# A change to a kernel

A Trainium2 kernel in raw Bass. Each change is traced through the code before it is run; then its result is given, and at the end why.

## The inputs

From the reference program:

~~~python
kernel_name = 'mk_vit_tower_cls_d1_tok_img1024_r4_911b40'
~~~

The reference program's inputs, by name, type and shape:

~~~text
x: float32 [32, 3, 256, 256]
cls_tok: float32 [1, 1, 256]
L0_tok_scharr: float32 [2, 1, 3, 3]
L0_attn_W1: float32 [256, 1024]
L0_attn_b1: float32 [1024]
L0_attn_W2: float32 [256, 256]
L0_attn_b2: float32 [256]
L0_attn_gamma: float32 [256]
L0_attn_beta: float32 [256]
L0_ffn_r1_w: float32 [128, 262]
L0_ffn_r1_b: float32 [128]
L0_ffn_r2_w: float32 [32, 128]
L0_ffn_w_up: float32 [32, 1024, 256]
L0_ffn_w_down: float32 [32, 256, 512]
L0_ffn_a_up: float32 [16, 256, 256]
L0_ffn_a_down: float32 [16, 256, 128]
~~~

## The kernel

This version passes the check below. Parts that the changes do not touch are left out, as marked.

~~~python
from contextlib import ExitStack
import numpy as np
import concourse.bass as bass
from concourse import mybir
P = 128
C3 = 3
D = 256
R = 256
S = R + 1
H = 16
DH = D // H
NE = 32
# ... lines 13 to 17 left out
SLOTS = 384
ROW = 259
LN_EPS = 1e-5
GRAY = (0.2989, 0.587, 0.114)
CAP_FACTOR = 1.25
OOB = 1 << 20
GW = 260
HB = 36
GSZ = GW * (R - 32 + HB)
GTOT = -(-2 * GSZ // P) * P
AW = R + 2
# ... lines 29 to 52 left out
def constants(nb):
    c = np.zeros((P, NC_), np.float32)
    p = np.arange(P)
    c[:, CI:CI + 128] = np.eye(128)
    for dy in range(3):
        for r in range(32):
            c[[HB * dx + r + dy for dx in range(3)], CSH + dy * 32 + r] = 1
# ... lines 60 to 74 left out
    c[:, CIE:CIE + 32] = np.arange(32) - 64
    c[:, CSB] = e * SLOTS - 1 - OOB
# ... lines 77 to 85 left out
    c[:, CEM:CEM + 96] = (nb * S + S + p)[:, None] + np.tile(np.arange(3) * P, NE)[None, :]
    c[:, CIO:CIO + 128] = np.arange(128)
# ... lines 88 to 95 left out
def build(nc, x, cls_rows, w1, b1uv, b1qk, w2, b2, gb, taps, r1w, r1s, r1m, r1b, r2w, wexp, consts, out,
          NB=32, CAP=321):
    f32, f32r, bf16, i32 = mybir.dt.float32, mybir.dt.float32r, mybir.dt.bfloat16, mybir.dt.int32
    ALU, ACT, AX = mybir.AluOpType, mybir.ActivationFunctionType, mybir.AxisListType
    NT = 2 * NB
    NTOK = NB * S
# ... lines 102 to 104 left out
    with ctx:
        names = set()
        def sb(name, shape, dt=f32):
            return ctx.enter_context(nc.sbuf_tensor(name, shape, dt))
        def sem(name):
            assert name not in names
            names.add(name)
            return ctx.enter_context(nc.semaphore(name))
        def dram(name, shape, dt=f32):
            return nc.dram_tensor(name, shape, dt, kind="Internal").ap()
        token_rows = dram("token_rows", [NTOK + SLOTS, ROW])
        pre_dram = dram("pre_dram", [NB, P, R])
        gray_dram = dram("gray_dram", [GTOT])
# ... lines 118 to 126 left out
        def s1(name, shape, dt=f32):
            return ph1.enter_context(nc.sbuf_tensor(name, shape, dt))
# ... lines 129 to 132 left out
        band = s1("band", [3 * HB, 2, 32])
# ... lines 134 to 138 left out
        cls_s = [s1(f"cls_s{i}", [64, R], f32r) for i in range(2)]
# ... lines 140 to 143 left out
        halo = [s1(f"halo{i}", [3 * HB, 8, R]) for i in range(2)]
# ... lines 145 to 152 left out
        sq = s1("sq", [P, 2, 2])
        ps_all = ctx.enter_context(nc.psum_tensor("ps_s", [P, 2, 2, 2, D], f32))
        ps_s = [ps_all[:, i] for i in range(2)]
        ps_av = [ctx.enter_context(nc.psum_tensor(f"ps_av{i}", [P, 512], f32)) for i in range(2)]
        ps_f = [ctx.enter_context(nc.psum_tensor(f"ps_f{i}", [P, 512], f32)) for i in range(2)]
        def wait(eng, s, value):
            if isinstance(value, int) and value <= 0:
                return
            eng.wait_ge(s, value)
        def mm3(o, lhs, rhs, first, last):
            lh, ll = lhs
            rh, rl = rhs
# ... lines 165 to 170 stand in the diff
        w2f = stage[:, 2048:2560].rearrange("p (k n) -> p k n", k=2)
        r1f = stage[:, 2560:2816].rearrange("p (k n) -> p k n", k=2)
        tapf = stage[0:3 * HB, 2816:2822]
        gbf = stage[:, 2834:2838]
        b2f = stage[:, 2840:3096]
        betaf = stage[:, 3096:3352].rearrange("p (k n) -> p k n", k=2)
        w2g = stage[:, 3352:3864].rearrange("p (k n) -> p k n", k=2)
        clsf = stage[:, 4248:4504]
        clsn = stage[:, 4504:4760]
        clst = stage[:, 4760:5016].rearrange("p (k n) -> p k n", k=2)
        qkcf = stage[:, 5016:5144].rearrange("p (m n) -> p m n", m=4)
        vcf = stage[:, 5656:6168]
        sccf = stage[:, 6168:6184]
        r1stf = stage[0:96, 6184:6312]
# ... lines 185 to 191 stand in the diff
                (cst[:, :], consts), (w1f, w1.rearrange("(k p) n -> p k n", p=P)), (w2f, w2.rearrange("(k p) n -> p k n", p=P)),
                (r1f, r1w.rearrange("(k p) n -> p k n", p=P)), (r1mf, r1m), (tapf, taps), (gbf, gb), (b2f, b2), (clsf, cls_rows),
                (b1uv_sb[:, :], b1uv), (b1qk_sb[:, :], b1qk), (r1b_c[:, :], r1b), (r2w_sb[:, :], r2w),
            ]
            @block.sync
# ... lines 197 to 210 stand in the diff
                nc.gpsimd.memset(r1stf, 0.0).then_inc(su_pool, 1)
                nc.gpsimd.memset(stw[:, :, :], 0.0)
                nc.gpsimd.memset(stats8[:, :, :], 0.0)
                nc.gpsimd.memset(n05[:, 0:2], -0.5)
                nc.gpsimd.memset(n05[:, 2:6], 0.5)
                nc.gpsimd.memset(cw[:, :, :], 0.0)
                nc.gpsimd.memset(vcf, 0.0).then_inc(su_pool, 1)
                pool.wait_ge(su_dve, 3)
                pool.wait_ge(su_pool, 2)
                nc.gpsimd.tensor_tensor(rs["z"][:, 0:1], ve["z"][:, 0:1], n05[:, 0:1], ALU.pow).then_inc(su_pool, 1)
            @block.vector
            def _(dve):
                tally = [0]
                def link(ins):
# ... lines 225 to 232 stand in the diff
                link(nc.vector.tensor_copy(w1s[:, 0, :, :], w1f))
                dve.wait_ge(su_pool, 3)
                link(nc.vector.tensor_scalar(clsn, clsf, mv["z"][:, 0, 0:1], rs["z"][:, 0:1], ALU.subtract, ALU.mult))
                for kt in range(2):
                    nc.vector.scalar_tensor_tensor(r1f[:, kt, :], r1mf, 1.0 / D, r1f[:, kt, :], ALU.mult, ALU.add)
# ... lines 238 to 243 stand in the diff
                nc.vector.tensor_tensor(w2s[:, 1, :, :], w2g, w2s[:, 0, :, :].bitcast(f32), ALU.subtract)
                for dy in range(3):
                    for f in range(2):
                        shift = cst[0:3 * HB, CSH + 32 * dy:CSH + 32 * dy + 32]
                        tap = tapf[:, f * 3 + dy:f * 3 + dy + 1]
                        if dy == 0:
                            last = nc.vector.tensor_scalar(band[:, f, :], shift, tap, None, ALU.mult)
                        else:
# ... lines 252 to 259 stand in the diff
                dve.wait_ge(su_act, 1)
                dve.wait_ge(su_pool, 2)
                for t in range(2):
                    nc.vector.memset(ps_av[t][:, :], 0.0)
                for a in range(2):
                    nc.vector.tensor_scalar(cw[:, a, :], cst[:, CMK:CMK + 32], qkcf[:, 2 + a, 0:1], None, ALU.mult)
                    nc.vector.tensor_scalar(cw[:, 2 + a, 0:8], cst[:, CQM:CQM + 8], qkcf[:, a, 0:1], None, ALU.mult)
                    nc.vector.tensor_scalar(bk4[:, 2 * a:2 * a + 2], b1qk_sb[:, 2:4], cst[:, CE2 + a:CE2 + a + 1], None, ALU.mult)
                link(nc.vector.tensor_tensor(
                    vcf[0:64, :].rearrange("p (e c x) -> p e c x", e=2, c=8)[:, :, :, 0:DH],
                    cst[0:64, CMV:CMV + 512].rearrange("p (e c x) -> p e c x", e=2, c=8)[:, :, :, 0:DH],
# ... lines 271 to 273 left out
                dve.wait_ge(r1s_loaded, 48)
                link(nc.vector.tensor_scalar(r1stf, r1stf, cst[0:96, CRS:CRS + 1], None, ALU.mult))
                link(nc.vector.tensor_copy(r1st[:, :], r1stf))
                nc.vector.scalar_tensor_tensor(r1st[:, :], r1st[:, :].bitcast(f32), cst[0:96, CM2:CM2 + 1], r1stf, ALU.mult, ALU.add)
                dve.wait_ge(su_act, 2)
                link(nc.vector.tensor_tensor(ccv[0:32, :].rearrange("p (h d) -> p h d", d=DH),
                                             uvc[0:32, 256:512].rearrange("p (h d) -> p h d", d=DH),
                                             sccf[0:32, :].unsqueeze(2).to_broadcast([32, H, DH]), ALU.mult))
            @block.tensor
            def _(pe):
                pe.wait_ge(su_dve, 5)
# ... lines 285 to 291 stand in the diff
                                                clst[:, kt, 0:32], start=kt == 0, stop=kt == 1)
                last.then_inc(su_pe, 1)
                for kt in range(2):
                    nc.tensor.matmul(ps_f[1][:, :], clst[:, kt, :], w1f[:, kt, 0:512], start=kt == 0, stop=kt == 1)
                for kt in range(2):
                    last = nc.tensor.matmul(ps_av[0][:, 0:256], betaf[:, kt, :], w2f[:, kt, :], start=kt == 0, stop=kt == 1)
                last.then_inc(su_pe, 1)
                pe.wait_ge(su_dve, 14)
                for a in range(2):
                    last = nc.tensor.matmul(ps_av[1][0:32, 8 * a:8 * a + 8], qkcf[:, a, :], cw[:, a, 0:8], start=True, stop=True)
# ... lines 302 to 318 stand in the diff
        h0b = [h0b_all[:, i] for i in range(4)]
        xn = s1("xn", [P, 2, D])
        xt = s1("xt", [P, 2, 2, D], f32r)
        q2 = [s1(f"q2{i}", [P, 2, D]) for i in range(2)]
        k2 = [s1(f"k2{i}", [P, 2, 2, D]) for i in range(2)]
        uv_all = s1("uv", [P, 2, 2, 512])
        uv = [uv_all[:, i] for i in range(2)]
        at = s1("at", [P, 4, 4, 2, AW])
        clf = s1("clf", [P, R])
        avs = s1("avs", [P, 4, AW])
        y = s1("y", [P, 2, D])
        z = s1("z", [P, 2, D])
        zt = s1("zt", [P, 2, 2, D], f32r)
        h2 = s1("h2", [P, 2, D])
        xf = s1("xf", [P, 2, D])
# ... lines 334 to 341 stand in the diff
        clt_ps, clt_out = sem("clt_ps"), sem("clt_out")
        cls_kept, avt_ps, y_done = (sem(n) for n in ("cls_kept", "avt_ps", "y_done"))
        stat_z, ve_z, rs_z, z_done, zt_ps, zt_hi, zt_done, w2_ps, h2_done, h2_out = (sem(n) for n in ("stat_z", "ve_z", "rs_z", "z_done", "zt_ps", "zt_hi", "zt_done", "w2_ps", "h2_done", "h2_out"))
        stat_h, ve_h, rs_h, xf_done, xf_out, axf_done = (sem(n) for n in ("stat_h", "ve_h", "rs_h", "xf_done", "xf_out", "axf_done"))
        ratio_a, ratio, sq_root, mins, st_raw, st_hi, st_done, st_ps, xft_ps, xft_hi, xft_done, stt_done, r1_ps, pre_done = (sem(n) for n in ("ratio_a", "ratio", "sq_root", "mins", "st_raw", "st_hi", "st_done", "st_ps", "xft_ps", "xft_hi", "xft_done", "stt_done", "r1_ps", "pre_done"))
        pre_out = sem("pre_out")
# ... lines 348 to 353 stand in the diff
        UNITS = ["B0", "A0", "E", "D0", "D1", "G0", "B1", "D2", "A1", "D3", "B2", "B3", "B4", "D4"]
        LAG = {"E": 0, "G": -2, "D": -1, "B": 1, "A": 2}
        READ = {"B0": (xt_done, 1, 1), "E": (cls_act, 1, 1), "D0": (y_done, 2, 1), "D1": (y_done, 2, 2),
                "A0": (abs_done, 2, 1), "G0": (pre_done, 1, 1), "B1": (qk_act, 2, 1), "D2": (zt_done, 1, 1),
                "B2": (qk_act, 2, 2), "A1": (abs_done, 2, 2), "D3": (h2_done, 1, 1),
                "B3": (uv_sum, 2, 1), "B4": (uv_sum, 2, 2), "D4": (xft_done, 1, 1)}
        def bank_free(pe, n, unit):
            k = UNITS.index(unit) - 2
            for _ in range(14):
                step, u = (n, UNITS[k]) if k >= 0 else (n - 1, UNITS[k + 14])
                m = step + LAG[u[0]]
                if has(m):
                    s, per, ev = READ[u]
                    pe.wait_ge(s, m * per + ev)
                    return
                k -= 2
                if k < -14:
                    return
        def bank(unit):
            return ps_f[UNITS.index(unit) % 2]
        images = ExitStack()
        block = images.enter_context(nc.Block())
        @block.tensor
        def _(pe):
            def conv(n, r, m, hf, unit):
                if hf == 0:
                    pe.wait_ge(halo_loaded, 48 * (m + 1))
                bank_free(pe, n, unit)
                for f in range(2):
                    for j in range(4):
                        last = nc.tensor.matmul(bank(unit)[32 * j:32 * j + 32, 256 * f:256 * f + 256], band[:, f, :],
                                                halo[r % 2][:, 4 * hf + j, :], start=True, stop=True)
                last.then_inc(conv_done, 1)
            def transposes(n, unit, src, ready, value, done):
                pe.wait_ge(ready, value)
                bank_free(pe, n, unit)
                for hf in range(2):
                    for kt in range(2):
                        last = nc.tensor.transpose(bank(unit)[:, kt * 256 + hf * 128:kt * 256 + hf * 128 + 128],
                                                   src[:, hf, kt * 128:kt * 128 + 128], ident)
                last.then_inc(done, 1)
# ... lines 395 to 412 left out
            def cls_scores(n, r, m):
                bank_free(pe, n, "E")
                for a in range(2):
                    nc.tensor.matmul(bank("E")[32 * a:32 * a + 32, 0:R], cw[:, a, :], q2[r % 2][:, a, :], start=True, stop=True)
                for e in range(2):
                    for a in range(2):
                        last = nc.tensor.matmul(bank("E")[64 + 32 * a:96 + 32 * a, 0:R], cw[:, 2 + a, :], k2[r % 2][:, e, a, :],
# ... lines 420 to 436 left out
            def weighted(n, r, m, t):
# ... lines 438 to 444 left out
                for kt in range(2):
                    for j in range(4):
                        h = 8 * a + 2 * j + e
                        last = nc.tensor.matmul(o[32 * j:32 * j + 16, 0:R + 1], uv[r % 2][:, kt, 256 + h * 16:256 + h * 16 + 16],
                                                at[:, t, j, kt, 0:R + 1], start=kt == 0, stop=kt == 1)
# ... lines 450 to 537 left out
        def _(act):
            def body(n, r):
                a, b, c, d, e, gm = n + 2, n + 1, n, n - 1, n - 2, n + 3
                def silu_scores(t):
                    act.wait_ge(scores, 4 * c + t + 1)
                    wait(act, av_ps, 4 * (c - 1) + t + 1)
                    for i in range(2):
                        nc.scalar.activation(at[:, t, 2 * i:2 * i + 2, :, 0:R].rearrange("p j k q -> p (j k) q"),
                                             ps_s[i][:, :, :, :].rearrange("p j k q -> p (j k) q"), ACT.Silu).then_inc(attn, 1)
                def abs_edges(hf):
                    act.wait_ge(conv_done, 2 * a + hf + 1)
                    wait(act, h0_done, 2 * a + hf - 1)
                    nc.scalar.activation(edge[:, hf, :, :].rearrange("p f q -> p (f q)"), bank(("A0", "A1")[hf])[:, :], ACT.Abs).then_inc(abs_done, 1)
# ... lines 551 to 556 left out
                def silu_k():
                    act.wait_ge(qk_ps, 2 * b + 2)
                    for t in range(2):
                        for par in range(2):
                            last = nc.scalar.activation(k2[(r + 1) % 2][:, par, t, :], bank("B2")[:, 256 * t:256 * t + 256], ACT.Silu,
                                                        bias=bk4[:, 2 * par + t:2 * par + t + 1], scale=cst[:, CE2 + par:CE2 + par + 1])
# ... lines 563 to 568 left out
                def av_copy(t):
# ... lines 570 to 573 left out
                    nc.scalar.activation(avs[:, t, 0:R + 1], ps_av[t % 2][:, 0:R + 1], ACT.Copy).then_inc(av_out, 1)
                def turned_hi(dst, unit, ready, read, free, m, done):
                    act.wait_ge(ready, m + 1)
                    wait(act, read, free)
                    nc.scalar.activation(dst[:, 0, :, :].rearrange("p k t -> p (k t)"), bank(unit)[:, :], ACT.Copy).then_inc(done, 1)
# ... lines 579 to 584 left out
                if has(c):
                    act.wait_ge(cls_ps, c + 1)
                    wait(act, clt_ps, c)
                    wait(act, cls_ready, c)
                    wait(act, avt_ps, 2 * (c - 1))
                    nc.scalar.activation(clf[:, :], bank("E")[:, 0:R], ACT.Silu)
                    nc.scalar.activation(cls_s[r % 2][:, :], bank("E")[0:64, 0:R], ACT.Silu).then_inc(cls_act, 1)
                    silu_scores(1)
                    act.wait_ge(clt_ps, c + 1)
                    wait(act, av_ps, 4 * c)
                    nc.scalar.activation(at[:, :, :, :, R].rearrange("p (e a) j k -> p e a (j k)", a=2),
                                         ps_av[1][:, 320:448].rearrange("p (a e x) -> p e a x", a=2, e=8)[:, 0:2, :, :], ACT.Copy).then_inc(clt_out, 1)
                if has(e):
# ... lines 598 to 608 stand in the diff
                    act.wait_ge(r1_ps, e + 1)
                    wait(act, pre_out, 16 * e)
                    nc.scalar.activation(pre[:, :], bank("G0")[:, 0:256], ACT.Copy).then_inc(pre_done, 1)
                if has(c):
                    av_copy(0)
                if has(d):
                    turned_hi(zt, "D2", zt_ps, w2_ps, d, d, zt_hi)
                if has(c):
                    silu_scores(2)
                if has(a):
                    abs_edges(1)
                if has(c):
# ... lines 621 to 640 left out
        def _(dve):
# ... lines 642 to 659 left out
            def body(n, r):
                a, b, c, d, e, gm = n + 2, n + 1, n, n - 1, n - 2, n + 3
                def edges(hf):
                    dve.wait_ge(abs_done, 2 * a + hf + 1)
                    if hf == 0:
                        wait(dve, h0b_done, a)
                    nc.vector.tensor_tensor(h0[:, hf, :], edge[:, hf, 0, :], edge[:, hf, 1, :], ALU.add).then_inc(h0_done, 1)
# ... lines 667 to 681 left out
                if has(c):
                    dve.wait_ge(cls_act, c + 1)
                    nc.vector.scalar_tensor_tensor(cls_s[r % 2][:, :], cls_s[r % 2][:, :].bitcast(f32), cst[0:64, CLC:CLC + 1], clf[0:64, :],
                                                   ALU.mult, ALU.add).then_inc(cls_ready, 1)
                if has(d):
                    gated(0)
                    gated(1)
                if has(e):
                    dve.wait_ge(st_hi, e + 1)
                    nc.vector.scalar_tensor_tensor(stt[:, :], stt[:, :].bitcast(f32), cst[0:96, CM3:CM3 + 1], bank("G0")[0:96, 256:512],
                                                   ALU.mult, ALU.add).then_inc(stt_done, 1)
# ... lines 693 to 710 stand in the diff
                    dve.wait_ge(h0b_done, d + 1)
                    wait(dve, h2_out, 32 * d)
                    nc.vector.tensor_tensor(h2[:, :, :], bank("D3")[:, :].rearrange("p (a q) -> p a q", a=2), h0b[(r - 1) % 4][:, :, :],
                                            ALU.add).then_inc(h2_done, 1)
                    dve.wait_ge(h2_done, d + 1)
                    norm_stats(h2, "h", bnh, stat_h, ve_h, LN_EPS, d)
                if has(a):
                    edges(1)
                    dve.wait_ge(h0_done, 2 * a + 2)
                    norm_stats(h0, "a", bna, stat_a, ve_a, LN_EPS, a)
                if has(d):
# ... lines 722 to 737 left out
                if has(d):
# ... lines 739 to 745 left out
                    nc.vector.tensor_scalar(stats8[:, :, 1], sq[:, :, 1], (float(D) / (D - 1)) ** 0.5, None, ALU.mult)
                    nc.vector.tensor_scalar(stats8[:, :, 4], sq[:, :, 1], float(D) ** 0.5, None, ALU.mult).then_inc(st_raw, 1)
# ... lines 748 to 751 left out
                if has(c):
                    dve.wait_ge(av_out, 4 * c + 4)
                    mine = clsav[:, :, c] if isinstance(c, int) else clsav[:, :, bass.ds(c, 1)].rearrange("p t o -> p (t o)")
                    nc.vector.tensor_copy(mine, avs[:, :, R]).then_inc(cls_kept, 1)
            steps(dve, body)
        @block.gpsimd
        def _(pool):
# ... lines 759 to 761 left out
            def body(n, r):
# ... lines 763 to 772 left out
                if has(a):
                    pool.wait_ge(h0_done, 2 * a + 2)
                    wait(pool, h2_done, a - 3)
                    nc.gpsimd.tensor_tensor(h0b[(r + 2) % 4][:, :, :], h0[:, :, :],
                                            bias2[:, :].unsqueeze(1).to_broadcast([P, 2, D]), ALU.add).then_inc(h0b_done, 1)
                if has(d):
                    wait(pool, st_raw, d)
                    pool.wait_ge(rs_h, d + 1)
                    nc.gpsimd.tensor_tensor(sq[:, :, 0], mv["h"][:, :, 1], rs["h"][:, :], ALU.mult).then_inc(ratio_a, 1)
                    pool.wait_ge(ratio_a, d + 1)
                    nc.gpsimd.tensor_tensor(sq[:, :, 1], sq[:, :, 0], rs["h"][:, :], ALU.mult).then_inc(ratio, 1)
                    pool.wait_ge(ratio, d + 1)
                    nc.gpsimd.tensor_tensor(sq[:, :, 1], sq[:, :, 1], n05[:, 2:4], ALU.pow).then_inc(sq_root, 1)
# ... lines 786 to 815 stand in the diff
                        sp.dma_start(out[bass.ds(d * S + 1 + 128 * hf, 128), :], h2[:, hf, :]).then_inc(h2_out, 16)
                    sp.wait_ge(xf_done, d + 1)
                    for hf in range(2):
                        sp.dma_start(token_rows[bass.ds(d * S + 1 + 128 * hf, 128), 0:D], xf[:, hf, :]).then_inc(xf_out, 16)
            steps(sp, body)
            sp.wait_ge(h2_out, 32 * NB)
            sp.wait_ge(xf_out, 32 * NB)
            sp.wait_ge(pre_out, 16 * NB)
        images.close()
        def chain(eng, s):
            tally = [0]
            def link(ins, value=None):
                tally[0] += 1
                assert value is None or value == tally[0], (value, tally[0])
                ins.then_inc(s, 1)
                eng.wait_ge(s, tally[0])
# ... lines 832 to 837 left out
        hid_load = [sem(f"hid_load{c}") for c in range(4)]
        hid_act = sem("hid_act")
# ... lines 840 to 843 left out
        cls_load, ct_dve, ct_pe, ct_pool, ct_act, cls_var, cls_out = (sem(n) for n in ("cls_load", "ct_dve", "ct_pe", "ct_pool", "ct_act", "cls_var", "cls_out"))
        B = slice(0, NB)
        clsr = h0[:, 0, :]
        by_image = token_rows[0:NTOK, :].rearrange("(b s) w -> b s w", s=S)
        Z_, ZT_, VH_, XF_, SQ_, ST_, XT_, PRE_ = 6, 8, 11, 12, 16, 20, 23, 24
        @block.sync
        def _(sp):
            sp.dma_start(h0[:, 1, :], cls_rows).then_inc(cls_load, 16)
            for c in range(4):
                sp.dma_start(hid[c][:, 0:TI * P].rearrange("p (m t) -> p m t", t=R),
                             pre_dram[c * JN:(c + 1) * JN].rearrange("m p t -> p m t")).then_inc(hid_load[c], 16)
            sp.wait_ge(ct_dve, VH_)
            sp.dma_start(out[0:NTOK, :].rearrange("(b s) w -> b s w", s=S)[:, 0, :], h2[B, 0, :]).then_inc(cls_out, 16)
# ... lines 857 to 860 left out
        def _(dve):
# ... lines 862 to 878 left out
            zps = ps_f[0][:, 0:256].rearrange("p (k t) -> p k t", k=2)
# ... lines 880 to 882 left out
            link(nc.vector.tensor_tensor(h2[B, 0, :], ps_f[1][B, 0:256], clsr[B, :], ALU.add))
# ... lines 884 to 891 left out
            nc.vector.tensor_scalar(sq[B, 0, 0:1], mv["x"][B, 0, 1:2], float(D) / (D - 1), None, ALU.mult)
# ... lines 893 to 898 left out
            link(nc.vector.tensor_scalar(stats8[B, 0, 4:5], sq[B, 0, 1:2], float(D) ** 0.5, None, ALU.mult))
# ... lines 900 to 909 left out
            link(nc.vector.tensor_copy(pre_cls[:, :], ps_f[1][:, 256:384]), PRE_)
# ... lines 911 to 934 left out
        def _(pe):
# ... lines 936 to 944 left out
            for kt in range(2):
                last = nc.tensor.transpose(ps_f[0][:, 128 * kt:128 * kt + 128], z[:, 0, kt * 128:kt * 128 + 128], ident)
# ... lines 947 to 949 left out
            for kt in range(2):
                last = mm3(ps_f[1][:, 0:256], (zt[:, 0, kt, 0:128], zt[:, 1, kt, 0:128]), (w2s[:, 0, kt, :], w2s[:, 1, kt, :]), kt == 0, kt == 1)
# ... lines 952 to 954 left out
            for kt in range(2):
                last = nc.tensor.transpose(ps_f[0][:, 128 * kt:128 * kt + 128], xf[:, 0, kt * 128:kt * 128 + 128], ident)
# ... lines 957 to 961 left out
            for kt in range(2):
                mm3(ps_f[1][:, 256:384], (r1ws[:, 0, kt, :], r1ws[:, 1, kt, :]), (xft[:, 0, kt, 0:128], xft[:, 1, kt, 0:128]), kt == 0, False)
            nc.tensor.matmul(ps_f[1][:, 256:384], r1st[:, :], stt[:, 0:128], start=False, stop=True).then_inc(ct_pe, 1)
# ... lines 965 to 975 left out
        up_load = [sem("up_load0"), sem("up_load1")]
        down_load = [sem("down_load0"), sem("down_load1")]
        router = ExitStack()
        def s2(name, shape, dt=f32):
            return router.enter_context(nc.sbuf_tensor(name, shape, dt))
# ... lines 981 to 988 left out
        def region(at_, shape, dt=f32):
            n = int(np.prod(shape[1:])) // (2 if dt == bf16 else 1)
# ... lines 991 to 1048 left out
        banks = [ps_av[0], ps_av[1], ps_f[0], ps_f[1]]
# ... lines 1050 to 1061 left out
        rt_dve, d_ready, gap_ready, exp_done, gap_done, meta_ready, score_ready, clsk_ready = (sem(n) for n in (
            "rt_dve", "d_ready", "gap_ready", "exp_done", "gap_done", "meta_ready", "score_ready", "clsk_ready"))
        se_ps, secls_ps, se_act, se_ready, cand_set, counted, signs, totals, cut_set = (sem(n) for n in (
            "se_ps", "secls_ps", "se_act", "se_ready", "cand_set", "counted", "signs", "totals", "cut_set"))
        sign_done, x_act, x_dve, sum_ps, off_step, off_set, v_ready, kept_ready, vt_ps, vcls_ps = (sem(n) for n in (
            "sign_done", "x_act", "x_dve", "sum_ps", "off_step", "off_set", "v_ready", "kept_ready", "vt_ps", "vcls_ps"))
        hot_hi, hip_done, hot_done, inv_ps, meta_out = (sem(n) for n in ("hot_hi", "hip_done", "hot_done", "inv_ps", "meta_out"))
# ... lines 1069 to 1081 left out
        def _(act):
# ... lines 1083 to 1087 left out
            for b in range(2, 4):
                last = nc.scalar.activation(se[:, 2 * b:2 * b + 2, 1:S], banks[b][:, :].rearrange("p (j s) -> p j s", j=2), ACT.Copy)
            last.then_inc(se_act, 1)
            act.wait_ge(se_ready, 1)
            for b in range(BITS - 1):
                act.wait_ge(cand_set, b + 1)
                with nc.allow_low_precision(reason="whole numbers below 2048"):
                    nc.scalar.activation(junk_a, score_a, ACT.Sign, bias=cand[:, 0:1].bitcast(f32), scale=-1.0,
                                         accum_out=tally2[:, 1:2]).then_inc(signs, 1)
            act.wait_ge(cut_set, 1)
            nc.scalar.activation(weighed[:, SCV:CH], score_e[:, SCV:CH], ACT.Sign, bias=cutf[:, 0:1], scale=-1.0).then_inc(sign_done, 1)
            act.wait_ge(sign_done, 1)
            nc.scalar.activation(cand_x[:, SCV:CH], weighed[:, SCV:CH], ACT.Relu, bias=one_c[:, 0:1], scale=-float(LEV - 1),
                                 accum_out=cnt_a[:, 1:2]).then_inc(x_act, 1)
            act.wait_ge(sum_ps, 1)
            nc.scalar.activation(above_n[:, 0:1], ps_s[1][:, 0, 0, 3:4], ACT.Identity, bias=big_c[:, 0:1], scale=1.0 / LEV).then_inc(off_step, 1)
# ... lines 1104 to 1107 left out
            for k in range(2):
                act.wait_ge(hot_hi, k + 1)
                for hf in range(2):
                    o, i = (t[:, 0:NT, 0:H3].rearrange("p (j f c) h -> p f j c h", f=2, c=4)[:, hf] for t in (hi_pt[k], at_hi[k]))
                    nc.scalar.activation(o, i, ACT.Copy, scale=cst[:, CP1 + hf:CP1 + hf + 1])
                nc.scalar.activation(hi_pt[k][:, NT, 0:H3], at_hi[k][:, NT, :], ACT.Copy, scale=0.0).then_inc(hip_done, 1)
        @block.tensor
        def _(pe):
# ... lines 1116 to 1146 left out
            for k in range(2):
                pe.wait_ge(hip_done, k + 1)
                for i, (q0, q1) in enumerate(pieces):
                    pe.wait_ge(hot_done, len(pieces) * k + i + 1)
                    for q in range(q0, q1):
                        last = nc.tensor.matmul(ps_f[0][:, 0:2 * H3], at_lo[k][:, q, :], hi_pt[k][:, q, :],
# ... lines 1153 to 1155 left out
        def _(dve):
            tally = {}
            def link(ins, s=rt_dve):
                tally[s] = tally.get(s, 0) + 1
                ins.then_inc(s, 1)
                dve.wait_ge(s, tally[s])
# ... lines 1162 to 1214 left out
            for b in range(BITS):
# ... lines 1216 to 1223 left out
                if last_b:
                    link(nc.vector.tensor_scalar(takei[:, :], ps_s[1][:, 0, 0, 0:1], float(CAP), 1.0, ALU.is_ge, ALU.mult))
                else:
                    link(nc.vector.tensor_scalar(takef[:, :], ps_s[1][:, 0, 0, 0:1], 2.0, ps_s[1][:, 0, 0, 1:2], ALU.mult, ALU.is_ge))
                if b < 22:
                    link(nc.vector.scalar_tensor_tensor(cand[:, :], takef[:, :], float(bit), base[:, :], ALU.mult, ALU.add), cand_set)
                else:
                    if not last_b:
                        link(nc.vector.tensor_scalar(takei[:, :], takef[:, :], float(bit), None, ALU.mult))
                    link(nc.vector.tensor_tensor(to[0][:, :], base[:, :], takei[:, :], ALU.bitwise_or), to[1])
            link(nc.vector.tensor_scalar(cutf[:, :], cut[:, :].bitcast(f32), TINY, None, ALU.max), cut_set)
            link(nc.vector.tensor_scalar(cand_x[:, 0:SCV], score_e[:, 0:SCV], cutf[:, 0:1], float(LEV - 1), ALU.is_gt, ALU.mult))
# ... lines 1236 to 1264 left out
            link(nc.vector.scalar_tensor_tensor(slot_i[:, :, :], slot1[:, :, :], float(CAP), slot1[:, :, :], ALU.is_le, ALU.mult))
# ... lines 1266 to 1280 left out
            nc.vector.tensor_scalar(vacant[:, :], ps_f[0][:, H3:2 * H3], 0.0, None, ALU.is_equal)
            link(nc.vector.tensor_scalar(source[:, :], ps_f[0][:, H3:2 * H3], float(S), -float(S), ALU.mult, ALU.add))
            nc.vector.tensor_tensor(vacant[:, :], vacant[:, :], cst[:, CEM:CEM + H3], ALU.mult)
            link(nc.vector.tensor_tensor(source[:, :], source[:, :], ps_f[0][:, 0:H3], ALU.add))
            link(nc.vector.tensor_tensor(slot_token[:, :], source[:, :], vacant[:, :], ALU.add))
            link(nc.vector.memset(slot_token[0:1, 0:H3:3], NTOK))
# ... lines 1287 to 1292 left out
        def s3(name, shape, dt=f32):
            return experts.enter_context(nc.sbuf_tensor(name, shape, dt))
# ... lines 1295 to 1305 left out
        xe_load = [sem("xe_load0"), sem("xe_load1")]
        w_hi_up, w_hi_dn, w_lo_up, w_lo_dn, xet_ps, xet_hi, xet_done = (sem(n) for n in ("w_hi_up", "w_hi_dn", "w_lo_up", "w_lo_dn", "xet_ps", "xet_hi", "xet_done"))
        up_ps, gate_act, h_done, h_hi, h_lo, down_ps, ye_done = (sem(n) for n in ("up_ps", "gate_act", "h_done", "h_hi", "h_lo", "down_ps", "ye_done"))
        w_part, w_ready, added, tail_clear = (sem(n) for n in ("w_part", "w_ready", "added", "tail_clear"))
# ... lines 1310 to 1313 left out
        def there(m):
            return not isinstance(m, int) or 0 <= m < NE
# ... lines 1316 to 1325 left out
        def load_count(m, r, per):
            return (m // 2 + 1) * per if isinstance(m, int) else (m + (2 - r)) * (per // 2)
        @block.sync
        def _(sp):
            def load_up(m, r):
                if there(m):
                    if isinstance(m, int) and m == 2:
                        sp.wait_ge(xe_load[0], 16 * ST)
                    wait(sp, w_lo_up, UPP * (m - 1))
                    sp.dma_start(raw[r][:, 0:WDN], wexp[bass.ds(m, 1), :, 0:WDN].rearrange("o p w -> (o p) w")).then_inc(up_load[r], 16)
            def load_down(m, r):
                if there(m):
                    wait(sp, w_lo_dn, DNP * (m - 1))
                    sp.dma_start(raw[r][:, WDN:WCOL], wexp[bass.ds(m, 1), :, WDN:WCOL].rearrange("o p w -> (o p) w")).then_inc(down_load[r], 16)
            def body(n, r):
                if not isinstance(n, int) or n >= 0:
# ... lines 1342 to 1345 left out
        def _(pe):
# ... lines 1347 to 1395 left out
            def turn(m, r):
# ... lines 1397 to 1400 left out
                for kt in range(2):
                    for st, (s0, w) in enumerate(slot_tiles):
                        last = nc.tensor.transpose(ps_f[kt][:, s0:s0 + w], xe[r][0:w, st, kt * 128:kt * 128 + 128], ident[0:w, 0:w])
                    last.then_inc(xet_ps, 1)
            def body(n, r):
# ... lines 1406 to 1408 left out
                if isinstance(n, int) and n == NE:
# ... lines 1410 to 1423 left out
        def _(act):
# ... lines 1425 to 1429 left out
            def split_up(m, r, k, first=False):
                if not there(m) or isinstance(m, int) and m < 2 and not first:
# ... lines 1432 to 1436 left out
                nc.scalar.activation(whi[r][:, lo:hi], raw[r][:, lo:hi], ACT.Copy).then_inc(w_hi_up, 1)
            def split_down(m, r, k):
# ... lines 1439 to 1444 left out
                nc.scalar.activation(whi[r][:, lo:hi], raw[r][:, lo:hi], ACT.Copy).then_inc(w_hi_dn, 1)
            def weigh(m, r, st):
# ... lines 1447 to 1453 left out
                nc.scalar.activation(ye[r][0:w, st, :], ps_av[(ST * r + st) % 2][0:w, 0:D], ACT.Copy,
                                     scale=weight[r][0:w, st:st + 1]).then_inc(ye_done, 1)
            def turned_hi(m, r):
# ... lines 1457 to 1459 left out
                for kt in range(2):
                    act.wait_ge(xet_ps, 2 * m + kt + 1)
                    nc.scalar.activation(xet[r][:, 0, kt, :], ps_f[kt][:, 0:CW], ACT.Copy).then_inc(xet_hi, 1)
            def body(n, r):
                if isinstance(n, int) and n == -1:
# ... lines 1465 to 1492 left out
        def _(dve):
# ... lines 1494 to 1517 left out
            def row_weight(m, r):
                dve.wait_ge(xe_load[r], load_count(m, r, 16 * ST))
                wait(dve, ye_done, ST * (m - 1))
                mine = cst[:, CIO + m:CIO + m + 1] if isinstance(m, int) else cst[:, bass.ds(m + CIO, 1)]
# ... lines 1522 to 1525 left out
            def turned_lo(m, r):
                if not there(m):
                    return
                for kt in range(2):
                    dve.wait_ge(xet_hi, 2 * m + kt + 1)
                    last = nc.vector.tensor_tensor(xet[r][:, 1, kt, :], ps_f[kt][:, 0:CW], xet[r][:, 0, kt, :].bitcast(f32), ALU.subtract)
                last.then_inc(xet_done, 1)
            def up_lo(m, r, k, first=False):
                if there(m) and (first or not isinstance(m, int) or m >= 2):
# ... lines 1535 to 1538 left out
            def body(n, r):
                if isinstance(n, int) and n == -1:
# ... lines 1541 to 1567 left out
        def _(pool):
            last_row = pool.to_reg(NTOK + SLOTS - 1)
            def gather(m):
# ... lines 1571 to 1575 left out
                for st, (s0, w) in enumerate(slot_tiles):
                    nc.gpsimd.indirect_dma_start(
                        out=xe[r][0:w, st, :], out_offset=None, in_=token_rows,
                        in_offset=bass.IndirectOffsetOnAxis(ap=slot_token[0:w, 3 * m + st:3 * m + st + 1], axis=0),
# ... lines 1580 to 1586 left out
            for m in range(NE):
                gather(m + 2)
                wait(pool, added, 16 * ST * m)
                for st, (s0, w) in enumerate(slot_tiles):
                    pool.wait_ge(ye_done, ST * m + st + 1)
                    nc.gpsimd.indirect_dma_start(
                        out=out, out_offset=bass.IndirectOffsetOnAxis(ap=slot_token[0:w, 3 * m + st:3 * m + st + 1], axis=0),
# ... lines 1594 to 1599 left out
def layouts(x, cls_tok, scharr, W1, b1, W2, b2, gamma, beta, r1_w, r1_b, r2_w, w_up, w_down, a_up, a_down):
    def spread(t):
        return np.broadcast_to(t.reshape(1, -1), (P, t.size))
# ... lines 1603 to 1605 left out
    def two(t):
        return np.repeat(t, NE // NG, 0)
    arrays = dict(
# ... lines 1609 to 1613 left out
        gb=np.concatenate([gamma.reshape(2, P).T, beta.reshape(2, P).T], 1),
        taps=np.repeat(scharr.reshape(2, 3, 3).transpose(2, 0, 1).reshape(3, 6), HB, 0), r1w=r1_w.T[0:D], r1s=r1_w.T[D:], r1m=spread(r1_w.T[D]), r1b=r1_b.reshape(HID, 1), r2w=r2_w.T,
        wexp=np.concatenate([k_tiles(w_up), two(k_tiles(a_up)), k_tiles(w_down), two(k_tiles(a_down))], 2),
        consts=constants(x.shape[0]))
    return {k: np.ascontiguousarray(v) for k, v in arrays.items()}
def kernel(x, cls_tok, L0_tok_scharr, L0_attn_W1, L0_attn_b1, L0_attn_W2, L0_attn_b2, L0_attn_gamma, L0_attn_beta,
# ... lines 1620 to 1624 left out
    laid = layouts(*[np.asarray(t) for t in given])
# ... lines 1626 to 1631 left out
    args.append(nc.dram_tensor("out_rows", [nb * S + SLOTS, D], mybir.dt.float32, kind="ExternalOutput").ap())
# ... lines 1633 to 1635 left out
~~~

## The check

Each version is built for the chip and then run in the instruction-level simulator with its race detector on. The run must end, and the outputs must be finite and agree with the reference within bounds. A version can fail by a data race, a semaphore race, a deadlock, NaN or inf, wrong values, a read of memory that it has not written, or a refusal by the build. The simulator fills memory that was never written with NaN and refuses most reads of bytes that still belong to an earlier tile.

## Change 1, to the kernel above

~~~diff
--- before.py
+++ after.py
@@ -165,6 +165,36 @@
             nc.tensor.matmul(o, lh, rh, start=first, stop=False)
             nc.tensor.matmul(o, ll, rh, start=False, stop=False)
             return nc.tensor.matmul(o, lh, rl, start=False, stop=last)
+        xb = s1("xb", [P, 2, C3, D])
+        g = s1("g", [P, 2, D])
+        x_loaded, gray_a, gray_sum, gray_out, halo_loaded = (sem(n) for n in ("x_loaded", "gray_a", "gray_sum", "gray_out", "halo_loaded"))
+        AHEAD = 2
+        def load_x(sp, m):
+            wait(sp, gray_sum, 2 * m)
+            for hf in range(2):
+                sp.dma_start(xb[:, hf, :, :], x[bass.ds(m, 1), :, hf * 128:hf * 128 + 128, :].rearrange(
+                    "o c p w -> p (o c) w")).then_inc(x_loaded, 16)
+        def store_gray(sp, m):
+            sp.wait_ge(gray_sum, 2 * m + 2)
+            sp.dma_start(bass.AP(gray_dram.tensor, (m % 2) * GSZ + GW + 1, [[GW, P], [P * GW, 2], [1, R]]), g[:, :, :]).then_inc(gray_out, 16)
+        def load_halo(sp, m):
+            sp.wait_ge(gray_out, 16 * (m + 1))
+            for dx in range(3):
+                sp.dma_start(halo[m % 2][HB * dx:HB * dx + HB, :, :],
+                             bass.AP(gray_dram.tensor, (m % 2) * GSZ + dx, [[GW, HB], [32 * GW, 8], [1, R]])).then_inc(halo_loaded, 16)
+        def gray_red(act, m):
+            act.wait_ge(x_loaded, 32 * (m + 1))
+            wait(act, gray_out, 16 * m)
+            nc.scalar.activation(g[:, :, :], xb[:, :, 0, :], mybir.ActivationFunctionType.Copy,
+                                 scale=float(np.float32(GRAY[0]) / 2)).then_inc(gray_a, 1)
+        def gray_green(dve, m):
+            dve.wait_ge(gray_a, m + 1)
+            nc.vector.scalar_tensor_tensor(g[:, :, :], xb[:, :, 1, :], float(np.float32(GRAY[1]) / 2), g[:, :, :],
+                                           ALU.mult, ALU.add).then_inc(gray_sum, 1)
+        def gray_blue(dve, m):
+            dve.wait_ge(gray_sum, 2 * m + 1)
+            nc.vector.scalar_tensor_tensor(g[:, :, :], xb[:, :, 2, :], float(np.float32(GRAY[2]) / 2), g[:, :, :],
+                                           ALU.mult, ALU.add).then_inc(gray_sum, 1)
         staging = ExitStack()
         stage = staging.enter_context(nc.sbuf_tensor("stage", [P, 6440], f32))
         w1f = stage[:, 0:2048].rearrange("p (k n) -> p k n", k=2)
@@ -185,7 +215,7 @@
         r1mf = stage[:, 6312:6440]
         zeros = staging.enter_context(nc.sbuf_tensor("zeros", [P, GTOT // P], f32))
         fill = zeros[:, 0:3 * ROW].rearrange("p (n w) -> p n w", w=ROW)
-        loaded, r1s_loaded, filled = sem("loaded"), sem("r1s_loaded"), sem("filled")
+        loaded, r1s_loaded, zeroed, filled, zero_set = (sem(n) for n in ("loaded", "r1s_loaded", "zeroed", "filled", "zero_set"))
         su_dve, su_act, su_pool, su_pe = sem("su_dve"), sem("su_act"), sem("su_pool"), sem("su_pe")
         with nc.Block() as block:
             loads = [
@@ -197,14 +227,22 @@
             def _(sp):
                 for o, i in loads:
                     sp.dma_start(o, i).then_inc(loaded, 16)
-                sp.wait_ge(su_dve, 3)
-                sp.dma_start(token_rows[NTOK:NTOK + SLOTS, :].rearrange("(n p) w -> p n w", p=P), fill[:, :, :]).then_inc(filled, 16)
-                sp.dma_start(out[NTOK:NTOK + SLOTS, :].rearrange("(n p) w -> p n w", p=P), fill[:, :, 0:D]).then_inc(filled, 16)
-                sp.dma_start(gray_dram.rearrange("(p n) -> p n", p=P), zeros[:, :]).then_inc(filled, 16)
-                sp.wait_ge(filled, 48)
+                load_x(sp, 0)
+                sp.wait_ge(zero_set, 1)
+                sp.dma_start(gray_dram.rearrange("(p n) -> p n", p=P), zeros[:, :]).then_inc(zeroed, 16)
                 sp.wait_ge(su_pool, 1)
                 for c in range(3):
                     sp.dma_start(r1stf[32 * c:32 * c + 6, :], r1s).then_inc(r1s_loaded, 16)
+                sp.wait_ge(zeroed, 16)
+                store_gray(sp, 0)
+                load_x(sp, 1)
+                load_halo(sp, 0)
+                sp.dma_start(token_rows[NTOK:NTOK + SLOTS, :].rearrange("(n p) w -> p n w", p=P), fill[:, :, :]).then_inc(filled, 16)
+                sp.dma_start(out[NTOK:NTOK + SLOTS, :].rearrange("(n p) w -> p n w", p=P), fill[:, :, 0:D]).then_inc(filled, 16)
+                store_gray(sp, 1)
+                load_x(sp, 2)
+                load_halo(sp, 1)
+                sp.wait_ge(filled, 32)
                 sp.wait_ge(r1s_loaded, 48)
             @block.gpsimd
             def _(pool):
@@ -225,8 +263,8 @@
                     tally[0] += 1
                     ins.then_inc(su_dve, 1)
                     dve.wait_ge(su_dve, tally[0])
+                nc.vector.memset(zeros[:, :], 0.0).then_inc(zero_set, 1)
                 dve.wait_ge(loaded, 16 * len(loads))
-                nc.vector.memset(zeros[:, :], 0.0)
                 link(nc.vector.bn_stats(bn["z"][:, 0, :], clsf))
                 link(nc.vector.bn_aggr(mv["z"][:, 0, :], bn["z"][:, 0, :]))
                 link(nc.vector.tensor_scalar(ve["z"][:, 0:1], mv["z"][:, 0, 1:2], LN_EPS, None, ALU.add))
@@ -238,6 +276,10 @@
                     nc.vector.tensor_scalar(betaf[:, kt, :], ident, 0.0, gbf[:, 2 + kt:3 + kt], ALU.mult, ALU.add)
                     last = nc.vector.tensor_scalar(w2g[:, kt, :], w2f[:, kt, :], gbf[:, kt:kt + 1], None, ALU.mult)
                 link(last)
+                dve.wait_ge(su_pe, 1)
+                link(nc.vector.tensor_copy(clst, ps_f[0][:, 0:256].rearrange("p (k n) -> p k n", k=2)))
+                gray_green(dve, 0)
+                gray_blue(dve, 0)
                 nc.vector.tensor_copy(w2s[:, 0, :, :], w2g)
                 link(nc.vector.tensor_copy(r1ws[:, 0, :, :], r1f))
                 nc.vector.tensor_tensor(w1s[:, 1, :, :], w1f, w1s[:, 0, :, :].bitcast(f32), ALU.subtract)
@@ -252,8 +294,8 @@
                             last = nc.vector.scalar_tensor_tensor(band[:, f, :], shift, tap, band[:, f, :], ALU.mult, ALU.add)
                     link(last)
                 link(nc.vector.tensor_tensor(r1ws[:, 1, :, :], r1f, r1ws[:, 0, :, :].bitcast(f32), ALU.subtract))
-                dve.wait_ge(su_pe, 1)
-                link(nc.vector.tensor_copy(clst, ps_f[0][:, 0:256].rearrange("p (k n) -> p k n", k=2)))
+                gray_green(dve, 1)
+                gray_blue(dve, 1)
                 dve.wait_ge(su_pe, 3)
                 nc.vector.tensor_tensor(uvp[:, 0, :], ps_f[1][:, :], b1uv_sb[:, :], ALU.add)
                 link(nc.vector.tensor_tensor(bias2[:, :], ps_av[0][:, 0:256], b2f, ALU.add))
@@ -285,7 +327,7 @@
                 for kt in range(2):
                     last = nc.tensor.transpose(ps_f[0][:, 128 * kt:128 * kt + 128], clsn[:, 128 * kt:128 * kt + 128], ident)
                 last.then_inc(su_pe, 1)
-                pe.wait_ge(su_dve, 12)
+                pe.wait_ge(su_dve, 7)
                 for m in range(4):
                     for kt in range(2):
                         last = nc.tensor.matmul(ps_s[0][:, 0, 0, 32 * m:32 * m + 32], w1f[:, kt, 512 + 128 * m:640 + 128 * m],
@@ -302,17 +344,17 @@
                 last.then_inc(su_pe, 1)
             @block.scalar
             def _(act):
+                gray_red(act, 0)
                 act.wait_ge(su_pe, 2)
                 act.wait_ge(loaded, 16 * len(loads))
                 for m in range(4):
                     nc.scalar.activation(qkcf[:, m, :], ps_s[0][:, 0, 0, 32 * m:32 * m + 32], ACT.Silu, bias=b1qk_sb[:, m:m + 1])
+                gray_red(act, 1)
                 act.wait_ge(su_dve, 13)
                 nc.scalar.activation(uvc[:, :], uvp[:, 0, :], ACT.Silu).then_inc(su_act, 1)
                 act.wait_ge(su_pe, 4)
                 nc.scalar.activation(sccf[0:32, :], ps_av[1][0:32, 0:16], ACT.Silu).then_inc(su_act, 1)
         staging.close()
-        xb = s1("xb", [P, 2, C3, D])
-        g = s1("g", [P, 2, D])
         edge = s1("edge", [P, 2, 2, D])
         h0 = s1("h0", [P, 2, D])
         h0b_all = s1("h0b", [P, 4, 2, D])
@@ -334,8 +376,7 @@
         axf = s1("axf", [P, 2, D])
         xft = s1("xft", [P, 2, 2, D], f32r)
         pre = s1("pre", [P, R])
-        x_loaded, gray_a, gray_sum, gray_out = (sem(n) for n in ("x_loaded", "gray_a", "gray_sum", "gray_out"))
-        halo_loaded, conv_done, abs_done, h0_done, h0b_done = (sem(n) for n in ("halo_loaded", "conv_done", "abs_done", "h0_done", "h0b_done"))
+        conv_done, abs_done, h0_done, h0b_done = (sem(n) for n in ("conv_done", "abs_done", "h0_done", "h0b_done"))
         stat_a, ve_a, rs_a, xn_done, xt_ps, xt_hi, xt_done = (sem(n) for n in ("stat_a", "ve_a", "rs_a", "xn_done", "xt_ps", "xt_hi", "xt_done"))
         qk_ps, qk_act, uv_ps, uv_sum, uv_act = (sem(n) for n in ("qk_ps", "qk_act", "uv_ps", "uv_sum", "uv_act"))
         cls_ps, cls_act, cls_ready, scores, attn, av_ps, av_out = (sem(n) for n in ("cls_ps", "cls_act", "cls_ready", "scores", "attn", "av_ps", "av_out"))
@@ -348,6 +389,8 @@
         bna, bnz, bnh = (sem(n) for n in ("bna", "bnz", "bnh"))
         def has(m):
             return not isinstance(m, int) or 0 <= m < NB
+        def grayed(m):
+            return has(m) and m >= AHEAD
         def steps(eng, body):
             for n in range(-3, NB + 2):
                 body(n, n % 4)
@@ -598,11 +641,8 @@
                     act.wait_ge(st_ps, e + 1)
                     wait(act, r1_ps, e)
                     nc.scalar.activation(stt[:, :], bank("G0")[0:96, 256:512], ACT.Copy).then_inc(st_hi, 1)
-                if has(gm):
-                    act.wait_ge(x_loaded, 32 * (gm + 1))
-                    wait(act, gray_out, 16 * gm)
-                    nc.scalar.activation(g[:, :, :], xb[:, :, 0, :], ACT.Copy,
-                                         scale=float(np.float32(GRAY[0]) / 2)).then_inc(gray_a, 1)
+                if grayed(gm):
+                    gray_red(act, gm)
                 if has(b):
                     silu_q()
                 if has(e):
@@ -693,18 +733,14 @@
                 if has(d):
                     dve.wait_ge(y_done, 2 * d + 2)
                     norm_stats(y, "z", bnz, stat_z, ve_z, LN_EPS * S * S, d)
-                if has(gm):
-                    dve.wait_ge(gray_a, gm + 1)
-                    nc.vector.scalar_tensor_tensor(g[:, :, :], xb[:, :, 1, :], float(np.float32(GRAY[1]) / 2), g[:, :, :],
-                                                   ALU.mult, ALU.add).then_inc(gray_sum, 1)
+                if grayed(gm):
+                    gray_green(dve, gm)
                 if has(d):
                     dve.wait_ge(rs_z, d + 1)
                     wait(dve, zt_ps, d)
                     normalise(z, y, "z", z_done)
-                if has(gm):
-                    dve.wait_ge(gray_sum, 2 * gm + 1)
-                    nc.vector.scalar_tensor_tensor(g[:, :, :], xb[:, :, 2, :], float(np.float32(GRAY[2]) / 2), g[:, :, :],
-                                                   ALU.mult, ALU.add).then_inc(gray_sum, 1)
+                if grayed(gm):
+                    gray_blue(dve, gm)
                 if has(d):
                     turned_lo(zt, bank("D2")[:, :], zt_hi, d, zt_done)
                     dve.wait_ge(w2_ps, d + 1)
@@ -786,30 +822,17 @@
             steps(pool, body)
         @block.sync
         def _(sp):
-            def load_x(m):
-                wait(sp, gray_sum, 2 * m)
-                for hf in range(2):
-                    sp.dma_start(xb[:, hf, :, :], x[bass.ds(m, 1), :, hf * 128:hf * 128 + 128, :].rearrange(
-                        "o c p w -> p (o c) w")).then_inc(x_loaded, 16)
             def body(n, r):
                 a, b, c, d, e, gm = n + 2, n + 1, n, n - 1, n - 2, n + 3
-                if isinstance(n, int) and n == -3:
-                    load_x(0)
-                if has(gm):
-                    ring = (r + 3) % 2
-                    sp.wait_ge(gray_sum, 2 * gm + 2)
-                    sp.dma_start(bass.AP(gray_dram.tensor, ring * GSZ + GW + 1, [[GW, P], [P * GW, 2], [1, R]]), g[:, :, :]).then_inc(gray_out, 16)
-                nx = n + 4
-                if has(nx) and (not isinstance(nx, int) or nx > 0):
-                    load_x(nx)
+                if grayed(gm):
+                    store_gray(sp, gm)
+                if grayed(gm + 1) and gm + 1 > AHEAD:
+                    load_x(sp, gm + 1)
                 if has(e):
                     sp.wait_ge(pre_done, e + 1)
                     sp.dma_start(pre_dram[bass.ds(e, 1), :, :].rearrange("o p t -> (o p) t"), pre[:, :]).then_inc(pre_out, 16)
-                if has(gm):
-                    sp.wait_ge(gray_out, 16 * (gm + 1))
-                    for dx in range(3):
-                        sp.dma_start(halo[(r + 3) % 2][HB * dx:HB * dx + HB, :, :],
-                                     bass.AP(gray_dram.tensor, ring * GSZ + dx, [[GW, HB], [32 * GW, 8], [1, R]])).then_inc(halo_loaded, 16)
+                if grayed(gm):
+                    load_halo(sp, gm)
                 if has(d):
                     sp.wait_ge(h2_done, d + 1)
                     for hf in range(2):
~~~

### Trace

1. The hunks, in order.
 - Hunk 1: `xb` and `g` move ahead of `stage`. Semaphores `x_loaded, gray_a, gray_sum, gray_out, halo_loaded` are made here, with helpers `load_x`, `store_gray`, `load_halo`, `gray_red`, `gray_green`, `gray_blue` and `AHEAD = 2`.
 - Hunk 2: new semaphores `zeroed`, `zero_set`.
 - Hunk 3: the setup sync queue gains gray loads, stores and halo loads for images 0 and 1, plus `load_x(sp, 2)`. The fill stores move later.
 - Hunk 4: `memset(zeros)` moves ahead of the `loaded` wait and increments `zero_set`.
 - Hunks 5, 6: the `clst` copy moves up; gray 0 and gray 1 are inserted on VectorE.
 - Hunk 7: the PE wait on `su_dve` goes from 12 to 7.
 - Hunk 8: ScalarE gets `gray_red` 0 and 1; the old `xb`, `g` allocations go.
 - Hunks 9 to 13: semaphore names, `grayed`, and steady-state calls for images 2 and up.

2. Space and lifetime. `xb` takes 2·3·256·4 = 6144 B and `g` 2048 B per partition. `stage` is 25760 B and `zeros` is 1057·4 = 4228 B. After `staging.close()` much more is allocated (`at` alone is 4·4·2·258·4 = 33024 B), so the setup peak grows little against the later one. `xb`, `g` and `halo` belong to `ph1` and are entered before `staging`, so the DMAs still in flight at its close do not target freed bytes. Reads of `zeros` are covered by `wait_ge(zeroed, 16)` and `wait_ge(filled, 32)`.

3. Do the `su_dve` numbers agree? Links: bn_stats 1, bn_aggr 2, `ve` 3, `w1s` 4, `clsn` 5, `w2g` 6, `clst` 7, `r1ws` 8, bands 9 to 11, `r1ws` low 12, `bias2` 13. The PE wait of 7 is exactly `clst`, and `betaf`, read by the later matmul, is finished by link 6. ScalarE's wait of 13 and the PE's 14 keep their meaning, since one link was only moved. The gray instructions increment `gray_sum`, not `su_dve`. Counts close.

4. Can setup deadlock? ScalarE's `gray_red(act, 0)` needs `x_loaded` 32, issued by sync with no wait (`wait(..., 0)` returns). VectorE reaches link 5 after `su_pool` 3, which Pool reaches after `su_dve` 3. PE then transposes, `su_pe` 1; VectorE does link 7 and gray 0, `gray_sum` 2. Sync passes `zero_set`, `su_pool` 1, `zeroed`, then `store_gray(0)` and `load_x(1)`. PE gives `su_pe` 2 after link 7; ScalarE runs the four SiLUs, then `gray_red(1)` on `x_loaded` 64 and `gray_out` 16. VectorE's gray 1 gets `gray_a` 2, `gray_sum` 4. Sync goes on, and `bias2` follows on `su_pe` 3. No cycle.

5. Are `xb`, `g` and `gray_dram` ordered? `load_x(1)` waits `gray_sum` 2, meaning blue 0 is done and red and green before it. `gray_red(1)` overwrites `g` only after `gray_out` 16. `gray_dram` is zeroed before any store because of `wait_ge(zeroed, 16)`. Image 0 uses ring offset 0 and image 1 offset `GSZ`, so `store_gray(1)` writes elsewhere than halo 0 reads. The memory accesses close.

6. Are the DMA semaphores each met by only one set of increments? `x_loaded`: `load_x(1)` is issued after `gray_sum` 2, which follows ScalarE's wait for 32, so the first 32 have all arrived. `gray_out`: `store_gray(1)` needs `gray_sum` 4, which follows `gray_red(1)`'s wait for 16. Both close.

7. `halo_loaded` remains. `load_halo(sp, 0)` issues three DMAs, each `.then_inc(halo_loaded, 16)`, total 48. Next sync issues the two fills, waits `gray_sum` 4, stores gray 1, loads x 2, and `load_halo(sp, 1)` waits `gray_out` 32, then issues three more on the same semaphore, total 96. Does any wait between the groups show the first 48 have arrived? `gray_sum` 4 derives from `gray_a` 2, `x_loaded` 64 and `gray_out` 16; none depends on `halo_loaded`. The closing waits are `filled` 32 and `r1s_loaded` 48, also unrelated. The only reader is `pe.wait_ge(halo_loaded, 48 * (m + 1))` in `conv`, in the next block.

8. So at m = 0 the PE waits for 48 while up to 96 may come from six DMAs. The Trainium skill's DMA page says completion is not FIFO per issuing engine, and that when two DMAs in flight share one semaphore the later one's early completions can fill the count before the earlier data lands. By count alone, say 40 from halo 0 and 8 from halo 1 would meet the wait. Neither issue order on the sync queue nor ending the block is shown to wait for these DMAs.

9. Was it so before? The old step −3 issued halo 0, and step −2 issued halo 1 after `gray_sum` 4, from gray instructions in the same step body as image 0's conv (a = n + 2 = 0). An `abs_edges(0)` or `edges(0)` ahead of ScalarE's or VectorE's gray work would chain `conv_done`, hence `halo_loaded` 48, before halo 1's issue. Those call lines are left out. Whatever they contain, the new setup block contains no conv, so no such chain can exist now between halo 0 and halo 1.

10. Steady state. `grayed(gm)` starts at n = −1, gm = 2; `load_x` resumes at image 3 because of `gm + 1 > AHEAD`, with `load_x(sp, 2)` made in setup. The last is gm = 31 at n = 28; `load_x(31)` at n = 27. `steps` uses integer n, so `m % 2` and `m >= AHEAD` are plain Python. Nothing is missed or doubled. Reuse of `halo[0]` by image 2 rests on the same left-out edge calls as before.

11. Operand checks. `gray_red` is an ACT Copy with a float scale on SBUF; `scalar_tensor_tensor` has two SBUF inputs both starting at partition 0. All DMAs are on sync, plain fp32. Legal.

12. Weighing: counts, space, data ordering and progress close. What stays open is `halo_loaded`: two unordered groups of three DMAs feed one semaphore, and the wait for 48 can be met by a mixture. In time the groups lie a full gray round apart, so values would likely come out right, but a detector judging by order should object to the semaphore at the first conv. The forecast is a semaphore race, with some chance that the timing gap hides it.

Verdict before the run: it fails with a semaphore race (chance of passing: 22 in 100).

### Result

The version failed with a semaphore race.

~~~text
SemaphoreRace: PE (I-243) waits for semaphore $104 halo_loaded >= 48, which can be met by SP (I-80) (incremented it to 16), SP (I-81) (incremented it to 32), SP (I-82) (incremented it to 48) and also by SP (I-91) (incremented it to 64), SP (I-92) (incremented it to 80), SP (I-93) (incremented it to 96): on hardware the wait may pass after either.
~~~

## Trying a fix

Steps 7 and 8 found it: PE (I-243) waits for `halo_loaded` 48, which SP's I-80 to I-82 (`halo[0]`) or I-91 to I-93 (`halo[1]`) can meet. `load_halo` must wait for the previous image's count; placed there, the wait covers every image.

~~~diff
--- before.py
+++ after.py
@@ -180,4 +180,5 @@
         def load_halo(sp, m):
             sp.wait_ge(gray_out, 16 * (m + 1))
+            wait(sp, halo_loaded, 48 * m)
             for dx in range(3):
                 sp.dma_start(halo[m % 2][HB * dx:HB * dx + HB, :, :],
~~~

Image 1's three increments now follow sync's wait for 48, and so the increments that PE counts; image 2's follow 96 in the same way. For image 0 `wait` returns at once. Each new wait needs only DMAs already issued on sync, so no cycle arises, and no space or count changes. The remaining risk is a second fault that stopping at the first conv hid, perhaps in left-out lines. Chance of passing: 88 in 100.

The patched version passed the check.

The pass confirms that the group of image 1, issued after sync's wait for 48, no longer disturbs PE's count; the patched version was not run on a chip. This cures the fault. It gives up any overlap of one image's halo load with the next. "`load_halo` must wait" is too strong: `sp.wait_ge(halo_loaded, 48)` before `load_halo(sp, 1)` in setup would order that pair too. The helper's later waits were not tested alone.

## Why change 1 failed

The rule: for a wait for at least a count, an increment that it did not count is safe if it is ordered after the wait, or after the increments that were counted. The Trainium skill's DMA page gives the hardware ground: DMAs in flight that share a semaphore can fill the count early. Before the change the halo loads sat in the steady loop beside the convs; the protection there likely came from edge calls that are partly left out.

On a chip. By the printed message the wait may pass after either group; that `halo[0]` could then be read incomplete is not shown (not run).

The trace in hindsight. The forecast of the trace was right, and steps 7 and 8 decided it. Step 9's account of the earlier protection rests on left-out edge calls. Step 10's closing remark is false: reuse of `halo[0]` by image 2 is ordered by printed lines, since ScalarE runs `abs_edges(1)` for image 0 at n = −2, with its `conv_done` wait, before `gray_red(act, 2)` at n = −1, and `load_halo(sp, 2)` follows from that. The result settles the doubt in step 12 over whether a time gap would hide the race: the checker reported it regardless. The patched version keeps the rest of the change, and its pass supports steps 3 to 6 on counts, progress and the other DMA semaphores.

To carry over. When DMA loads for several buffers are hoisted ahead of their consumer, check whether the later group's increments of a shared semaphore are still ordered after the consumer's wait for the earlier group, or after the increments which that wait counts; if they are ordered after neither, put a wait between the groups or give each buffer in flight its own semaphore, as the Trainium skill's DMA page advises.
